# A change to a kernel

A Trainium2 kernel in raw Bass for eight cores. Each change is traced through the code before it is run; then its result is given, and at the end why.

## The inputs

The reference program's inputs, by name, type and shape, before any split over the cores:

~~~text
x: float32 [2, 256, 512]
ctx_2048: float32 [2, 4096, 512]
mask_1xSxS2_ff0: float32 [1, 256, 4096]
L0_xattn_Wq: float32 [512, 2048]
L0_xattn_bq: float32 [2048]
L0_xattn_Wk: float32 [512, 512]
L0_xattn_bk: float32 [512]
L0_xattn_Wv: float32 [512, 512]
L0_xattn_bv: float32 [512]
L0_xattn_Wo: float32 [2048, 512]
L0_xattn_qn_w: float32 [128]
L0_xattn_kn_w: float32 [128]
L0_attn_wq: float32 [512, 512]
L0_attn_wk: float32 [512, 512]
L0_attn_wv: float32 [512, 512]
L0_attn_wo: float32 [512, 512]
L0_attn_lambda_q1: float32 [16]
L0_attn_lambda_k1: float32 [16]
L0_attn_lambda_q2: float32 [16]
L0_attn_lambda_k2: float32 [16]
L0_attn_subln_w: float32 [32]
L0_ffn_w_gate_up: float32 [4096, 512]
L0_ffn_w_proj: float32 [512, 2048]
~~~

## The kernel

This version passes the check below. Parts that the changes do not touch are left out, as marked.

~~~python
from contextlib import ExitStack
import concourse.bass as bass
from concourse import mybir
F32 = mybir.dt.float32
F32R = mybir.dt.float32r
BF16 = mybir.dt.bfloat16
ALU = mybir.AluOpType
ACT = mybir.ActivationFunctionType
AX = mybir.AxisListType
P = 128
BANK = 512
B, S, D = 2, 256, 512
SE = 4096
NH, NKV, HD = 16, 4, 128
GROUP = NH // NKV
DC = D // P
QT = S // P
# ... lines 18 to 21 left out
PARTS = 4
ER = SE // PARTS
ET = ER // P
ECH = ER // BANK
UNITS = NKV * QT
USC = ECH * GROUP
SCORES = UNITS * USC
STEPS = UNITS * ET
# ... lines 30 to 42 left out
class Memory:
# ... lines 44 to 51 left out
    def sb(self, name, shape, dt=F32):
        return self.ctx.enter_context(self.nc.sbuf_tensor(f"{self.tag}_{name}", shape, dt))
    def ps(self, name, shape=(P, BANK), dt=F32):
        return self.ctx.enter_context(self.nc.psum_tensor(f"{self.tag}_{name}", list(shape), dt))
    def sem(self, name):
        self.sems.append(self.nc.alloc_semaphore(f"{self.tag}_{name}"))
        return self.sems[-1]
def f32(ap):
    return ap.bitcast(F32)
def cross_order():
    order = []
# ... lines 63 to 65 left out
        for what, lag in ternary_lag.items():
# ... lines 67 to 76 left out
    def add(part, text):
        for word in text.split():
            order.append((word[0], part, int(word[1:])))
    exponentials = (0, 1, 3, 4)
    for part in range(PARTS):
        last = part == PARTS - 1
        if part == 0:
            add(part, first)
        if part >= 1:
            add(part, "V3")
        add(part, late)
        for n in range(STEPS):
            u, e = n // ET, n % ET
            if n + LEAD < SCORES:
# ... lines 91 to 100 stand in the diff
                v, due = divmod(n - exponentials[r], ET)
                if due == 0 and 1 <= v + 1 < UNITS:
                    order.append(("E", part, (v + 1) * GROUP + r))
            order.append(("W", part, n))
            if e == ET - 1:
# ... lines 106 to 113 stand in the diff
                order.append(("B", part, u + 1))
            ternary(part * STEPS + n)
            if not last:
                add(part + 1, early.get(n, ""))
            else:
                if e == 4 and u >= 1:
                    order.append(("O", part, u - 1))
                if e == 5 and u >= 1:
                    add(part, "b12" if u == UNITS - 1 else "")
                    order.append(("Z", part, u - 1))
# ... lines 124 to 135 stand in the diff
    order = cross_order()
    with ExitStack() as ctx:
        m = Memory(nc, ctx, "x")
        kT_hi = m.sb("kT_hi", [P, NKV, ER], F32R)
        kT_lo = m.sb("kT_lo", [P, NKV, ER], F32R)
        v_hi = m.sb("v_hi", [P, ET, BANK], F32R)
        v_lo = m.sb("v_lo", [P, ET, BANK], F32R)
        pT_hi = m.sb("pT_hi", [P, 2, BANK], F32R)
# ... lines 144 to 150 stand in the diff
        bv_sb = m.sb("bv", [P, NKV])
        nw = m.sb("nw", [P, 2])
        qscale = m.sb("qscale", [P, 2])
# ... lines 154 to 179 left out
        wq_hi, wq_lo = ((a[:, DC:2 * DC, :], b[:, :, BANK:2 * BANK]) for a, b in ((v_hi, kT_hi), (v_lo, kT_lo)))
        bq_sb = mask_sb.rearrange("p t e -> p (t e)")
        x, xn, qb, qn = (o[:, 2 * i:2 * i + 2] for i in range(4))
# ... lines 183 to 188 stand in the diff
        rs = m.sb("rs", [P, NKV])
        max_old = m.sb("max_old", [P, UNITS, GROUP])
        max_mid = m.sb("max_mid", [P, UNITS, GROUP])
# ... lines 192 to 198 stand in the diff
        tabs = m.sb("tabs", [P, 2, BANK], BF16)
        tsign = m.sb("tsign", [P, 2, BANK], BF16)
        tscale = m.sb("tscale", [P, BANK], BF16)
        tdelta = m.sb("tdelta", [P, BANK], BF16)
        tkeep = m.sb("tkeep", [P, BANK], BF16)
# ... lines 204 to 207 left out
        ps_oT = m.ps("ps_oT")
        ps_k = m.ps("ps_k")
        ps_v = m.ps("ps_v")
        ps_turn = m.ps("ps_turn")
# ... lines 212 to 242 left out
        qT_ps = m.sem("qT_ps")
# ... lines 244 to 259 left out
        kn_done = m.sem("kn_done")
        kT_ps = m.sem("kT_ps")
        kT_hi_done = m.sem("kT_hi_done")
        kT_lo_done = m.sem("kT_lo_done")
# ... lines 264 to 267 left out
        scored = m.sem("scored")
        exp_done = m.sem("exp_done")
        pT_ps = m.sem("pT_ps")
        pT_hi_done = m.sem("pT_hi_done")
# ... lines 272 to 279 stand in the diff
        alpha_done = m.sem("alpha_done")
        total_scaled = m.sem("total_scaled")
        total_done = m.sem("total_done")
# ... lines 283 to 290 stand in the diff
        x1_done = m.sem("x1_done")
        d_small_in = m.sem("d_small_in")
# ... lines 293 to 318 left out
        block = ctx.enter_context(nc.Block())
        def heads(a):
# ... lines 321 to 326 stand in the diff
                if tile < PARTS * ET:
                    if tile >= 2:
# ... lines 329 to 331 left out
            def load_queries(n):
                if n < PARTS * UNITS:
                    sp.wait_ge(s_ps, (n - 1) * USC)
# ... lines 335 to 338 left out
            def load_mask(part):
                if part >= 1:
                    sp.wait_ge(scored, part * SCORES)
# ... lines 342 to 351 left out
            def load_output_weights(pair):
                sp.wait_ge(cT_lo_done, PARTS * ET)
# ... lines 354 to 358 left out
            sp.dma_start(bk_sb[:, :], bk.partition_broadcast(P)).then_inc(bk_in, 16)
# ... lines 360 to 365 left out
            def load_query_bias(g):
                cols = slice(g * BANK, (g + 1) * BANK)
                sp.dma_start(bq_sb[:, cols], bq[cols].partition_broadcast(P)).then_inc(bq_in, 16)
# ... lines 369 to 373 left out
            sp.dma_start(bv_sb[:, :], bv).then_inc(bv_in, 16)
# ... lines 375 to 383 left out
            for what, part, i in order:
# ... lines 385 to 393 left out
                elif what == "S" and i % USC == USC - 1:
# ... lines 395 to 397 left out
                    if i == SCORES - 1 and part == PARTS - 1:
                        sp.wait_ge(scored, PARTS * SCORES)
                        sp.dma_start(dw[0], ins["dweights"][0]).then_inc(dw_in[0], 16)
# ... lines 401 to 409 left out
                elif what == "Qg":
                    sp.wait_ge(tr_done, i + 1)
                    sp.dma_start(ternary_dram[i], tr[:, i % 2, :]).then_inc(t_stored[i % 2], 16)
# ... lines 413 to 419 stand in the diff
                    sp.wait_ge(pT_ps, PARTS * STEPS - ET)
                    for k in (1, 2):
                        sp.dma_start(dw[k], ins["dweights"][k]).then_inc(dw_in[k], 16)
# ... lines 423 to 425 left out
        def _(pe):
            turn_free = []
            v_free = []
            def wait_free(free, sem, count):
                for waited in free:
                    pe.wait_ge(*waited)
                free[:] = [(sem, count)]
# ... lines 433 to 448 left out
            for what, part, i in order:
# ... lines 450 to 471 left out
                elif what == "Y":
# ... lines 473 to 480 left out
                    last.then_inc(qT_ps, 1)
                elif what == "K":
# ... lines 483 to 487 left out
                    if part * ET + i >= 1:
                        pe.wait_ge(ssq_done, part * ET + i)
                    project(part * ET + i, ps_k, 0, k_ps)
                elif what == "V":
                    wait_free(v_free, v_lo_done, part * ET + i + 1)
                    project(part * ET + i, ps_v, 1, v_ps)
                elif what == "x":
                    tile = part * ET + i
                    pe.wait_ge(kn_done, tile + 1)
                    wait_free(turn_free, kT_lo_done, tile + 1)
# ... lines 498 to 501 left out
                elif what == "S":
# ... lines 503 to 509 left out
                    if u == 0:
                        pe.wait_ge(kT_lo_done, part * ET + (c + 1) * (ET // ECH))
                    if n >= 2:
                        pe.wait_ge(scored, n - 1)
# ... lines 514 to 518 left out
                elif what == "T":
                    n, u, e = part * STEPS + i, i // ET, i % ET
                    if e == 0:
                        pe.wait_ge(exp_done, (part * UNITS + u + 1) * GROUP)
# ... lines 523 to 530 left out
                elif what == "W":
# ... lines 532 to 534 left out
                    if u == 0:
                        pe.wait_ge(v_lo_done, part * ET + e + 1)
                    if e == 0 and n >= 1:
                        pe.wait_ge(oT_done, part * UNITS + u)
                    for k, (v, w) in enumerate(((v_hi, pT_hi), (v_lo, pT_hi), (v_hi, pT_lo))):
# ... lines 540 to 565 stand in the diff
                    pe.wait_ge(w_lo_done, 2 * DC + (g + 1) * GROUP)
                    if i < QT:
                        pe.wait_ge(ssq_done, PARTS * ET)
# ... lines 569 to 576 left out
                elif what == "b":
                    pe.wait_ge(scored, PARTS * SCORES)
                    for _ in range(i):
                        nc.tensor.matmul(ps_s[1][:, 0:P], ident16[:, :], ident16[:, :], start=True, stop=True)
                elif what == "h":
                    pe.wait_ge(d_xn_done, i + 1)
                    pe.wait_ge(scored, PARTS * SCORES)
                    if i >= 1:
                        pe.wait_ge(d_xT_done, i)
                    for c in range(DC):
                        last = nc.tensor.transpose(ps_s[0][:, c * P:(c + 1) * P], d_xn[:, i, c * P:(c + 1) * P],
                                                   ident[:, :])
                    last.then_inc(d_xT_ps, 1)
# ... lines 590 to 596 stand in the diff
                            last = nc.tensor.matmul(d_ps_q[i][:, j * ROWS:(j + 1) * ROWS],
                                                    dw[0][:, c, a * P:(a + 1) * P], d_xT[:, c, 0:ROWS],
                                                    start=(c == 0), stop=(c == DC - 1))
                    last.then_inc(d_q_ps, 1)
                elif what == "k":
                    pe.wait_ge(d_xT_done, i + 1)
                    pe.wait_ge(dw_in[1], 16)
                    pe.wait_ge(pT_lo_done, PARTS * STEPS)
                    pe.wait_ge(d_qm_done, DC)
                    for a in range(DC):
                        for c in range(DC):
                            last = nc.tensor.matmul(d_ps_k[i][:, a * P:(a + 1) * P], dw[1][:, c, a * P:(a + 1) * P],
                                                    d_xT[:, c, i * P:(i + 1) * P], start=(c == 0), stop=(c == DC - 1))
                    last.then_inc(d_k_ps, 1)
# ... lines 611 to 617 stand in the diff
                    last.then_inc(d_v_ps, 1)
        @block.scalar
        def _(act):
            def split(slot):
                for c in range(DC):
                    act.wait_ge(w_in[slot][c], 16)
                    nc.scalar.copy(w_hi[slot][:, c, :], w_raw[slot][:, c, :]).then_inc(w_hi_done, 1)
            for what, part, i in order:
                if what == "M":
                    split(i)
                elif what == "D":
                    for t in range(QT):
                        act.wait_ge(xT_ps, t + 1)
                        nc.scalar.copy(pT_hi[:, t, :], ps_pT[t][:, :]).then_inc(xT_hi_done, 1)
                elif what == "w":
# ... lines 633 to 635 left out
                    for c in range(DC):
                        nc.scalar.copy(wq_hi[i % 2][:, c, :], wq_raw[(i + 1) % NKV][:, c, :]).then_inc(wq_hi_done, 1)
                elif what == "G":
                    act.wait_ge(qb_done, i + 1)
                    if i >= 2:
                        act.wait_ge(qT_ps, i - 1)
# ... lines 642 to 648 left out
                elif what == "Y":
                    act.wait_ge(qT_ps, i + 1)
# ... lines 651 to 663 left out
                elif what == "V":
                    tile = part * ET + i
                    act.wait_ge(v_ps, tile + 1)
                    if part >= 1:
                        act.wait_ge(pv_done, part * STEPS - ET + i + 1)
                    nc.scalar.copy(v_hi[:, i, :], ps_v[:, :]).then_inc(v_hi_done, 1)
                elif what == "X":
# ... lines 671 to 674 left out
                    nc.scalar.copy(kT_hi[:, :, i * P:(i + 1) * P],
                                   ps_turn[:, :].rearrange("p (g n) -> p g n", g=NKV)).then_inc(kT_hi_done, 1)
                elif what == "E":
                    u, r = i // GROUP, i % GROUP
                    unit = part * UNITS + u
                    act.wait_ge(scored, part * SCORES + u * USC + USC - GROUP + r + 1)
                    if unit >= 2:
                        act.wait_ge(total_done, unit - 1)
                    nc.scalar.activation(p[:, u % 2, r, :], p[:, u % 2, r, :], ACT.Exp,
# ... lines 684 to 694 stand in the diff
                    act.wait_ge(pT_ps, n + 1)
# ... lines 696 to 713 stand in the diff
                        act.wait_ge(tback_done, i - 1)
                    nc.scalar.activation(tabs[:, i % 2, :], tw[:, :], ACT.Abs).then_inc(tabs_done, 1)
# ... lines 716 to 721 stand in the diff
                        act.wait_ge(y_ps, (g - 1) * QT)
                    else:
                        act.wait_ge(v_ps, PARTS * ET)
# ... lines 725 to 736 stand in the diff
                    nc.scalar.activation(lexp, dots, ACT.Exp).then_inc(lexp_done, 1)
                elif what == "h":
                    act.wait_ge(d_xT_ps, i + 1)
                    nc.scalar.copy(d_xT[:, :, i * P:(i + 1) * P], ps_s[0][:, :].rearrange("p (c n) -> p c n", c=DC))\
# ... lines 741 to 749 left out
        def _(dve):
            def split(slot):
                for c in range(DC):
                    dve.wait_ge(w_hi_done, slot * DC + c + 1)
                    nc.vector.tensor_tensor(w_lo[slot][:, c, :], w_raw[slot][:, c, :], f32(w_hi[slot][:, c, :]),
                                            ALU.subtract).then_inc(w_lo_done, 1)
            for what, part, i in order:
# ... lines 757 to 765 left out
                elif what == "N":
                    for t in range(QT):
                        dve.wait_ge(rstd_done, t + 1)
                        nc.vector.tensor_scalar(xn[:, t, :], x[:, t, :], mv[:, t, 0:1], rstd[:, t:t + 1],
                                                ALU.subtract, ALU.mult).then_inc(xn_done, 1)
# ... lines 771 to 775 left out
                elif what == "w":
                    if i >= 2:
                        dve.wait_ge(q_ps, (i - 1) * QT)
                    for c in range(DC):
                        dve.wait_ge(wq_hi_done, i * DC + c + 1)
                        nc.vector.tensor_tensor(wq_lo[i % 2][:, c, :], wq_raw[(i + 1) % NKV][:, c, :],
                                                f32(wq_hi[i % 2][:, c, :]), ALU.subtract).then_inc(wq_lo_done, 1)
                elif what == "G":
# ... lines 784 to 789 left out
                    nc.vector.tensor_tensor(qb[:, slot, :], ps_s[slot][:, :], bq_sb[:, g * BANK:(g + 1) * BANK],
                                            ALU.add).then_inc(qb_done, 1)
                elif what == "Y":
                    if i == 0:
                        dve.wait_ge(nw_in, 32)
                        nc.vector.tensor_tensor(qscale[:, 0:1], nw[:, 0:1], nw[:, 1:2], ALU.mult).then_inc(scale_done, 1)
# ... lines 796 to 808 left out
                elif what == "K":
                    tile = part * ET + i
                    dve.wait_ge(k_ps, tile + 1)
                    if tile >= 1:
                        dve.wait_ge(kn_done, tile)
                    else:
                        dve.wait_ge(bk_in, 16)
                    nc.vector.tensor_tensor(kb[:, :], ps_k[:, :], bk_sb[:, :], ALU.add).then_inc(kb_done, 1)
# ... lines 817 to 830 left out
                elif what == "X":
                    tile = part * ET + i
                    dve.wait_ge(kT_hi_done, tile + 1)
                    nc.vector.tensor_tensor(kT_lo[:, :, i * P:(i + 1) * P],
                                            ps_turn[:, :].rearrange("p (g n) -> p g n", g=NKV),
                                            f32(kT_hi[:, :, i * P:(i + 1) * P]), ALU.subtract).then_inc(kT_lo_done, 1)
                elif what == "S":
                    n, u, c, r = part * SCORES + i, i // USC, i // GROUP % ECH, i % GROUP
                    unit = part * UNITS + u
# ... lines 840 to 846 stand in the diff
                    if unit >= 2 and r == 0:
                        dve.wait_ge(pT_ps, (unit - 2) * ET + (c + 1) * (ET // ECH))
                    if c >= 1:
                        dve.wait_ge(scored, n - GROUP + 1)
                    dve.sem_inc(dve_waited, 1)
                    before, after = (max_old, max_mid) if c == 0 else (max_mid, max_new)
                    nc.vector.tensor_tensor_reduce(
                        out=p[:, u % 2, r, c * BANK:(c + 1) * BANK], in0=ps_s[n % 2][:, :],
# ... lines 855 to 866 stand in the diff
                    dve.wait_ge(pT_hi_done, n + 1)
                    nc.vector.tensor_tensor(pT_lo[:, n % 2, :], ps_pT[n % 2][:, :], f32(pT_hi[:, n % 2, :]),
                                            ALU.subtract).then_inc(pT_lo_done, 1)
# ... lines 870 to 879 left out
                elif what == "P":
                    slot, r = i // GROUP % 2, i % GROUP
# ... lines 882 to 905 stand in the diff
                    dve.wait_ge(tsign_done, PIECES)
                    nc.vector.tensor_reduce(half1, ident[:, :].rearrange("p (j c) -> p j c", c=DH), AX.X, ALU.add)\
                      .then_inc(d_setup, 1)
                    dve.wait_ge(d_setup, 1)
                    nc.vector.tensor_scalar(half, half1, float(DH) ** -0.5, None, ALU.mult).then_inc(d_setup, 1)
# ... lines 911 to 913 left out
                    nc.vector.tensor_tensor(prod, lam[:, 0:4:2, :], lam[:, 1:4:2, :], ALU.mult).then_inc(d_setup, 1)
# ... lines 915 to 917 left out
                    nc.vector.tensor_tensor(ldiff, lexp[:, 1:2], lexp[:, 0:1], ALU.subtract).then_inc(d_setup, 1)
# ... lines 919 to 923 left out
                    nc.vector.tensor_scalar(fold, fold1, factor[:, 0:1], None, ALU.mult).then_inc(d_setup, 1)
                    nc.vector.tensor_scalar(subs, sub, 1.0 - LAMBDA_INIT, None, ALU.mult).then_inc(d_setup, 1)
                elif what == "n":
                    dve.wait_ge(y_ps, UNITS - QT + i + 1)
                    dve.wait_ge(x_again, QT * 16)
                    nc.vector.tensor_tensor(o[:, i, :], ps_y[i][:, :], o[:, QT + i, :], ALU.add).then_inc(x1_done, 1)
# ... lines 930 to 935 left out
                    nc.vector.tensor_scalar(d_xn[:, i, :], o[:, i, :], d_mv[:, i, 0:1], d_rstd[:, i:i + 1],
                                            ALU.subtract, ALU.mult).then_inc(d_xn_done, 1)
                elif what == "m":
                    dve.wait_ge(d_q_ps, i + 1)
                    dve.wait_ge(pT_ps, PARTS * STEPS)
# ... lines 941 to 946 left out
        def _(pool):
            nc.gpsimd.memset(neghalf[:, :], -0.5).then_inc(ready, 1)
            nc.gpsimd.memset(headeps[:, :], HD * 1e-6).then_inc(ready, 1)
            nc.gpsimd.memset(ones[:, :], 1.0).then_inc(ready, 1)
            nc.gpsimd.memset(ident[:, :], 0.0).then_inc(cleared, 1)
            nc.gpsimd.memset(ident16[:, :], 0.0).then_inc(cleared, 1)
            nc.gpsimd.memset(blocks[:, :], 0.0).then_inc(blocks_done, 1)
            pool.wait_ge(cleared, 2)
# ... lines 955 to 961 stand in the diff
            for half in range(2):
                nc.gpsimd.memset(blocks[half * QG:(half + 1) * QG, half * QG:(half + 1) * QG], 1.0)\
                  .then_inc(blocks_done, 1)
            pool.wait_ge(blocks_done, 3)
            pool.wait_ge(ready, 5)
            pool.wait_ge(init_done, 2)
            for what, part, i in order:
                if what == "L":
                    for t in range(QT):
                        pool.wait_ge(mv_done, t + 1)
                        nc.gpsimd.tensor_scalar(veps[:, t:t + 1], mv[:, t, 1:2], LN_EPS, None, ALU.add)\
# ... lines 973 to 976 left out
                elif what == "G":
                    slot = i % 2
                    pool.wait_ge(qssq_done, i + 1)
                    nc.gpsimd.tensor_tensor(qvar[:, :], qssq[:, :], headeps[:, 0:GROUP], ALU.add).then_inc(qvar_done, 1)
                    pool.wait_ge(qvar_done, i + 1)
                    nc.gpsimd.tensor_tensor(qrs[:, :], qvar[:, :], neghalf[:, 0:GROUP], ALU.pow).then_inc(qrs_done, 1)
# ... lines 983 to 992 stand in the diff
                    nc.gpsimd.tensor_tensor(var[:, :], ssq[:, :], headeps[:, 0:NKV], ALU.add).then_inc(var_done, 1)
                    pool.wait_ge(var_done, tile + 1)
# ... lines 995 to 997 left out
                        pool.wait_ge(kT_ps, tile)
                    nc.gpsimd.tensor_tensor(heads(kn[:, :]), heads(kb[:, :]), over_heads(rs[:, :]), ALU.mult)\
# ... lines 1000 to 1029 stand in the diff
                      .then_inc(d_veps_done, 1)
                    pool.wait_ge(d_veps_done, i + 1)
                    nc.gpsimd.tensor_tensor(d_rstd[:, i:i + 1], d_veps[:, i:i + 1], neghalf[:, 0:1], ALU.pow)\
# ... lines 1033 to 1039 left out
                elif what == "Qf":
# ... lines 1041 to 1050 left out
                    nc.gpsimd.tensor_tensor(tr[:, i % 2, :], tdelta[:, :], tkeep[:, :], ALU.mult).then_inc(tr_done, 1)
def tail_stage(nc, ident, ident16, neghalf, ones, x1, spare, diff_inputs, dw_o_dram, dw_o_in, ternary_dram, out, stored):
    kT, v, qm, fold, subs = diff_inputs
    with ExitStack() as ctx:
# ... lines 1055 to 1097 left out
        exp_done = m.sem("exp_done")
# ... lines 1099 to 1146 left out
        def _(sp):
            sp.dma_start(dw_o[:, :, :], dw_o_dram).then_inc(dw_o_in, 16)
            for i in range(4):
                n = GU_PIECES // 4
                sp.dma_start(gu[:, i * n:(i + 1) * n].rearrange("p k c n -> p k (c n)"),
                             ternary_dram[i * n:(i + 1) * n].rearrange("k p n -> p k n")).then_inc(gu_in, 16)
            sp.dma_start(pr[:, :].rearrange("p k c n -> p k (c n)"),
                         ternary_dram[GU_PIECES:PIECES].rearrange("k p n -> p k n")).then_inc(pr_in, 16)
# ... lines 1155 to 1158 left out
        def _(dve):
# ... lines 1160 to 1163 left out
            def turning(n):
                dve.wait_ge(exp_done, n + 1)
                nc.vector.reciprocal(rsum[:, 2 * n:2 * n + 2], sums[:, 2 * n:2 * n + 2]).then_inc(rsum_done, 1)
                dve.wait_ge(rsum_done, n + 1)
                nc.vector.tensor_tensor(turn[:, 2 * n:2 * n + 2, :], fold[:, :].unsqueeze(1)
                                        .to_broadcast([P, 2, ROWS]), rsum[:, 2 * n:2 * n + 2].unsqueeze(2)
                                        .to_broadcast([P, 2, ROWS]), ALU.mult).then_inc(turn_done, 1)
# ... lines 1171 to 1207 left out
            turned = ps_zT[:, 0:DC * ROWS].rearrange("p (c n) -> p c n", c=DC)
# ... lines 1209 to 1256 left out
        def _(act):
# ... lines 1258 to 1288 left out
            def gate(n):
                act.wait_ge(g_ps, n + 1)
                nc.scalar.activation(en[:, n, :], ps_g[n], ACT.Exp, scale=-1.0).then_inc(en_done, 1)
            def parts(n):
                act.wait_ge(h_done, n + 1)
                nc.scalar.copy(hb[0][:, n, :], h[:, n, :]).then_inc(hb_done[0], 1)
                nc.scalar.activation(hsq[:, n, :], h[:, n, :], ACT.Square).then_inc(hsq_done, 1)
                act.wait_ge(hr_done, n + 1)
                nc.scalar.copy(hb[1][:, n, :], hr[:, n, :]).then_inc(hb_done[1], 1)
# ... lines 1298 to 1302 left out
        def _(pe):
            def score(n):
                a = n * 2 // HC
                if n >= 3:
                    pe.wait_ge(exp_done, n - 2)
# ... lines 1308 to 1313 left out
            def transpose(n):
                pe.wait_ge(turn_done, n + 1)
                if n >= 2:
                    pe.wait_ge(cT_done, n - 1)
                for j in range(2):
                    for t in range(QT):
                        k = (j * QT + t) * ROWS
                        last = nc.tensor.matmul(ps_c[n % 2][:, k:k + ROWS], e[:, 2 * n + j, t * P:(t + 1) * P],
                                                turn[:, 2 * n + j, :], start=True, stop=True)
                last.then_inc(cT_ps, 1)
# ... lines 1324 to 1346 left out
            pe.wait_ge(exp_done, PAIRS)
# ... lines 1348 to 1411 left out
def perceiver_layer(nc, ins, out):
    with ExitStack() as ctx:
        m = Memory(nc, ctx, "all")
        ident = m.sb("ident", [P, P])
# ... lines 1416 to 1423 left out
        dw = [mask_sb[:, :, :].rearrange("p t e -> p (t e)")]
        dw += [p[:, 0, i:i + 2, :].rearrange("p r e -> p (r e)") for i in (0, 2)]
        dw = [a.rearrange("p (c n) -> p c n", c=DC) for a in dw]
        dw_in = [m.sem(f"dw_in{i}") for i in range(4)]
        d_qm = p[:, 1, 0:2, :].rearrange("p r e -> p (r e)").rearrange("p (c j n) -> p c j n", c=DC, j=2 * HC)
        d_kT, d_v = (p[:, 1, i, :].rearrange("p (a b) -> p a b", a=a) for i, a in ((2, DC), (3, QT)))
        fold, subs = tw[:, 0:ROWS], tw[:, ROWS:ROWS + 1]
        diff_inputs = (d_kT, d_v, d_qm, fold, subs)
# ... lines 1432 to 1439 stand in the diff
    ins = {name: nc.dram_tensor(f"in_{name}", shape, F32, kind="ExternalInput").ap() for name, shape in shapes.items()}
    out = nc.dram_tensor("out", (ROWS, D), F32, kind="ExternalOutput").ap()
# ... lines 1442 to 1484 left out
~~~

## The check

Each version is built for the chip and then run in the instruction-level simulator with its race detector on. The run must end, and the outputs must be finite and agree with the reference within bounds. A version can fail by a data race, a semaphore race, a deadlock, NaN or inf, wrong values, a read of memory that it has not written, or a refusal by the build. The simulator fills memory that was never written with NaN and refuses most reads of bytes that still belong to an earlier tile.

## Change 1, to the kernel above

~~~diff
--- before.py
+++ after.py
@@ -91,10 +91,6 @@
                 order.append(("S", part, n + LEAD))
             if n + 2 < STEPS:
                 order.append(("T", part, n + 2))
-            if e == (1 if last else 4) and u >= 1:
-                order.append(("j", part, u - 1))
-            if last and e == 4 and u >= 1:
-                order.append(("y", part, u - 1))
             if not last and n in turned_keys:
                 order.append(("x", part + 1, turned_keys[n]))
             for r in range(GROUP):
@@ -106,8 +102,20 @@
                 order.append(("U", part, u))
             if n + 2 < STEPS:
                 order.append(("H", part, n + 2))
-            if e == (1 if last else 4) and u >= 1:
+            if e == 0 and part >= 1:
+                order.append(("a", part, u))
+            if e == 3 and part >= 1:
+                order.append(("R", part, u))
+            if e == (1 if last else 2) and u >= 1 and part >= 1:
                 order.append(("J", part, u - 1))
+            if e == 1 and last:
+                order.append(("r", part, u))
+            if e == 2 and last:
+                order.append(("g", part, u))
+            if e == 5 and last:
+                order.append(("t", part, u))
+            if e == 6 and part >= 1:
+                order.append(("F", part, u))
             if e == 6 and u + 1 < UNITS:
                 order.append(("A", part, u + 1))
             if e == 7 and u + 1 < UNITS:
@@ -124,12 +132,12 @@
                 add(part, {STEPS - 5: "c0", STEPS - 1: "n0"}.get(n, ""))
                 if n in output_weights:
                     order.append(("P", part, output_weights.index(n)))
-        if not last:
-            add(part, "j7 J7")
-    add(PARTS - 1, "b10 j7 J7 b8 h0 b14 q0 y7 O7 q1 Z7 m0 m1 k0 n1 h1 v0 k1 v1")
+        if 1 <= part and not last:
+            add(part, "J7")
+    add(PARTS - 1, "b10 J7 b8 h0 b14 O7 Z7 q0 q1 m0 m1 k0 n1 h1 v0 k1 v1")
     return order
 def cross_attention_stage(nc, ident, ident16, neghalf, headeps, ones, p, mask_sb, o, tw, ins, q_dram, ternary_dram,
-                          dw, dw_in, diff_inputs):
+                          factor_dram, dw, dw_in, diff_inputs):
     d_kT, d_v, d_qm, fold, subs = diff_inputs
     x_dram, context, mask, Wq, bq, Wkv, bk, bv, Wo, ffn_w = (
         ins[n] for n in ("x", "context", "mask", "Wq", "bq", "Wkv", "bk", "bv", "Wo", "ffn_w"))
@@ -144,7 +152,7 @@
         pT_lo = m.sb("pT_lo", [P, 2, BANK], F32R)
         q = m.sb("q", [P, 2, 2, BANK], F32R)
         oT = m.sb("oT", [P, BANK])
-        oN = m.sb("oN", [P, BANK])
+        alphaB = m.sb("alphaB", [P, BANK])
         w_hi = [m.sb(f"w_hi{i}", [P, DC, BANK], F32R) for i in range(2)]
         w_lo = [m.sb(f"w_lo{i}", [P, DC, BANK], F32R) for i in range(2)]
         bk_sb = m.sb("bk", [P, BANK])
@@ -183,6 +191,7 @@
         wo_raw = c_in
         oF_hi, oF_lo = cT_hi[:, 0].rearrange("p c n -> p (c n)"), cT_lo[:, 0].rearrange("p c n -> p (c n)")
         kb = m.sb("kb", [P, BANK])
+        rB = kb
         kn = m.sb("kn", [P, BANK])
         ssq = m.sb("ssq", [P, NKV])
         var = m.sb("var", [P, NKV])
@@ -192,7 +201,6 @@
         max_new = m.sb("max_new", [P, UNITS, GROUP])
         total = m.sb("total", [P, UNITS, GROUP])
         rtotal = m.sb("rtotal", [P, UNITS, GROUP])
-        beta = m.sb("beta", [P, UNITS, GROUP])
         part_sum = m.sb("part_sum", [P, 2, GROUP])
         diff = m.sb("diff", [P, 2, GROUP])
         alpha = m.sb("alpha", [P, 2, GROUP])
@@ -272,8 +280,11 @@
         pT_lo_done = m.sem("pT_lo_done")
         pv_done = m.sem("pv_done")
         oT_done = m.sem("oT_done")
-        oN_ps = m.sem("oN_ps")
-        oN_done = m.sem("oN_done")
+        alpha_stored = [m.sem(f"alpha_stored{i}") for i in range(2)]
+        alphaB_in = m.sem("alphaB_in")
+        rtotal_stored = [m.sem(f"rtotal_stored{i}") for i in range(2)]
+        rB_in = m.sem("rB_in")
+        o_summed = m.sem("o_summed")
         init_done = m.sem("init_done")
         diff_done = m.sem("diff_done")
         max_kept = m.sem("max_kept")
@@ -283,8 +294,6 @@
         o_scaled = m.sem("o_scaled")
         joined = m.sem("joined")
         rtotal_done = m.sem("rtotal_done")
-        beta_done = m.sem("beta_done")
-        oF_ps = m.sem("oF_ps")
         oF_hi_done = m.sem("oF_hi_done")
         oF_lo_done = m.sem("oF_lo_done")
         y_ps = m.sem("y_ps")
@@ -321,6 +330,10 @@
             return a.rearrange("p (h d) -> p h d", d=HD)
         def over_heads(a):
             return a.unsqueeze(2).to_broadcast([P, GROUP, HD])
+        def by_head(a):
+            return a.rearrange("p (h q) -> p h q", h=GROUP)
+        def turned(a):
+            return a.rearrange("p (q h) -> p h q", h=GROUP)
         @block.sync
         def _(sp):
             def load_context(tile):
@@ -413,7 +426,7 @@
                 elif what == "P" and i % 2 == 1 and i + 1 < NH:
                     load_output_weights((i + 1) // 2)
                 elif what == "O" and i == 2 * QT - 1:
-                    sp.wait_ge(oF_ps, 2 * QT)
+                    sp.wait_ge(oF_lo_done, 2 * QT)
                     for t in range(QT):
                         sp.dma_start(o[:, QT + t, :], x_dram[t]).then_inc(x_again, 16)
                 elif what == "T" and part == PARTS - 1 and i == STEPS - ET - 1:
@@ -540,26 +553,11 @@
                         last = nc.tensor.matmul(ps_oT[:, :], v[:, e, g * HD:(g + 1) * HD], w[:, n % 2, :],
                                                 start=(e == 0 and k == 0), stop=(e == ET - 1 and k == 2))
                     last.then_inc(pv_done, 1)
-                elif what == "j":
-                    unit = part * UNITS + i
-                    pe.wait_ge(oT_done, unit + 1)
-                    wait_free(turn_free, oN_done, unit + 1)
-                    for r in range(GROUP):
-                        last = nc.tensor.transpose(ps_turn[:, r * P:(r + 1) * P], oT[:, r * P:(r + 1) * P],
-                                                   ident[:, :])
-                    last.then_inc(oN_ps, 1)
                 elif what == "Qc":
                     pe.wait_ge(tabs_done, i + 1)
                     wait_free(v_free, tscale_done, i + 1)
                     nc.tensor.matmul(ps_v[:, :], blocks[:, :], tabs[:, i % 2, :], start=True, stop=True)\
                       .then_inc(tsum_ps, 1)
-                elif what == "y":
-                    pe.wait_ge(joined, part * UNITS + i + 1)
-                    wait_free(turn_free, oF_lo_done, i + 1)
-                    for r in range(GROUP):
-                        last = nc.tensor.transpose(ps_turn[:, r * P:(r + 1) * P], o[:, i, r * HD:(r + 1) * HD],
-                                                   ident[:, :])
-                    last.then_inc(oF_ps, 1)
                 elif what == "Z":
                     g, t = i // QT, i % QT
                     pe.wait_ge(oF_lo_done, i + 1)
@@ -590,7 +588,7 @@
                 elif what == "q":
                     pe.wait_ge(d_xT_done, 1)
                     pe.wait_ge(dw_in[0], 16)
-                    pe.wait_ge(oT_done, PARTS * UNITS)
+                    pe.wait_ge(o_summed, UNITS)
                     for j in range(2):
                         a = 2 * i + j
                         for c in range(DC):
@@ -611,7 +609,7 @@
                 elif what == "v":
                     pe.wait_ge(d_xT_done, i + 1)
                     pe.wait_ge(dw_in[2], 16)
-                    pe.wait_ge(oF_lo_done, UNITS)
+                    pe.wait_ge(kT_lo_done, PARTS * ET)
                     for c in range(DC):
                         last = nc.tensor.matmul(d_ps_v[i][:, :], d_xT[:, c, i * P:(i + 1) * P], dw[2][:, c, :],
                                                 start=(c == 0), stop=(c == DC - 1))
@@ -684,11 +682,15 @@
                                          bias=max_new[:, u, r:r + 1], scale=-1.0,
                                          accum_out=part_sum[:, u % 2, r:r + 1]).then_inc(exp_done, 1)
                 elif what == "B":
-                    unit = part * UNITS + i
-                    act.wait_ge(diff_done, unit + 1)
-                    if unit >= 2:
-                        act.wait_ge(o_scaled, unit - 1)
-                    nc.scalar.activation(alpha[:, unit % 2, :], diff[:, unit % 2, :], ACT.Exp).then_inc(alpha_done, 1)
+                    if part == 0:
+                        act.wait_ge(scored, (i + 1) * USC)
+                    else:
+                        k = (part - 1) * UNITS + i
+                        act.wait_ge(diff_done, k + 1)
+                        if k >= 2:
+                            act.wait_ge(alpha_stored[k % 2], k // 2 * 16)
+                            act.wait_ge(total_scaled, k - 1)
+                        nc.scalar.activation(alpha[:, k % 2, :], diff[:, k % 2, :], ACT.Exp).then_inc(alpha_done, 1)
                     nc.scalar.copy(max_old[:, i, :], max_new[:, i, :]).then_inc(max_kept, 1)
                 elif what == "H":
                     n = part * STEPS + i
@@ -696,18 +698,16 @@
                     if n >= 2:
                         act.wait_ge(pv_done, n - 1)
                     nc.scalar.copy(pT_hi[:, n % 2, :], ps_pT[n % 2][:, :]).then_inc(pT_hi_done, 1)
-                elif what == "U":
-                    unit = part * UNITS + i
-                    act.wait_ge(pv_done, (unit + 1) * ET)
-                    if unit >= 1:
-                        act.wait_ge(oN_ps, unit)
+                elif what == "U" and part == 0:
+                    act.wait_ge(pv_done, (i + 1) * ET)
+                    act.wait_ge(qT_ps, UNITS)
+                    nc.scalar.copy(o[:, i, :], ps_oT[:, :]).then_inc(oT_done, 1)
+                elif what == "U" and (part < PARTS - 1 or i < UNITS - 1):
+                    k = (part - 1) * UNITS + i
+                    act.wait_ge(pv_done, (part * UNITS + i + 1) * ET)
+                    if k >= 1:
+                        act.wait_ge(joined, k)
                     nc.scalar.copy(oT[:, :], ps_oT[:, :]).then_inc(oT_done, 1)
-                elif what == "J" and part < PARTS - 1:
-                    unit = part * UNITS + i
-                    act.wait_ge(oN_ps, unit + 1)
-                    if unit >= 1:
-                        act.wait_ge(joined, unit)
-                    nc.scalar.copy(oN[:, :], ps_turn[:, :]).then_inc(oN_done, 1)
                 elif what == "Qb":
                     act.wait_ge(tw_in, (i + 1) * 16)
                     if i >= 2:
@@ -716,6 +716,28 @@
                     if i >= 2:
                         act.wait_ge(tkept_done, i - 1)
                     nc.scalar.activation(tsign[:, i % 2, :], tw[:, :], ACT.Sign).then_inc(tsign_done, 1)
+                elif what == "a":
+                    k = (part - 1) * UNITS + i
+                    act.wait_ge(alpha_done, k + 1)
+                    nc.scalar.dma_start(factor_dram[k % 2], alpha[:, k % 2, :]).then_inc(alpha_stored[k % 2], 16)
+                elif what == "R":
+                    k = (part - 1) * UNITS + i
+                    act.wait_ge(alpha_stored[k % 2], (k // 2 + 1) * 16)
+                    if k >= 1:
+                        act.wait_ge(o_scaled, k)
+                    nc.scalar.dma_start(alphaB[:, :], factor_dram[k % 2].rearrange("q h -> (q h)").partition_broadcast(P))\
+                      .then_inc(alphaB_in, 16)
+                elif what == "g":
+                    act.wait_ge(rtotal_done, i + 1)
+                    nc.scalar.dma_start(factor_dram[2 + i % 2], rtotal[:, i, :]).then_inc(rtotal_stored[i % 2], 16)
+                elif what == "t":
+                    act.wait_ge(rtotal_stored[i % 2], (i // 2 + 1) * 16)
+                    if i >= 1:
+                        act.wait_ge(joined, (PARTS - 2) * UNITS + i)
+                    else:
+                        act.wait_ge(kn_done, PARTS * ET)
+                    nc.scalar.dma_start(rB[:, :], factor_dram[2 + i % 2].rearrange("q h -> (q h)").partition_broadcast(P))\
+                      .then_inc(rB_in, 16)
                 elif what == "P":
                     g, r = i // GROUP, i % GROUP
                     if g >= 2:
@@ -725,12 +747,12 @@
                     act.wait_ge(wo_in, (i // 2 + 1) * 16)
                     nc.scalar.copy(w_hi[g % 2][:, r, :], wo_raw[:, i % 2, :]).then_inc(w_hi_done, 1)
                 elif what == "O":
-                    act.wait_ge(oF_ps, i + 1)
+                    act.wait_ge(joined, (part - 1) * UNITS + i + 1)
                     if i >= 1:
                         act.wait_ge(y_ps, i)
                     if i == 0:
                         act.wait_ge(bv_in, 16)
-                    nc.scalar.activation(oF_hi[:, :], ps_turn[:, :], ACT.Identity,
+                    nc.scalar.activation(oF_hi[:, :], o[:, i, :], ACT.Identity,
                                          bias=bv_sb[:, i // QT:i // QT + 1]).then_inc(oF_hi_done, 1)
                 elif what == "c":
                     act.wait_ge(d_setup, 5)
@@ -840,7 +862,7 @@
                     dve.wait_ge(s_ps, n + 1)
                     if i == 0:
                         dve.wait_ge(mask_in, (part + 1) * QT * 16)
-                        dve.wait_ge(init_done, 3)
+                        dve.wait_ge(init_done, 1)
                         dve.wait_ge(wq_lo_done, NKV * DC)
                         if part >= 1:
                             dve.wait_ge(max_kept, part * UNITS)
@@ -855,12 +877,12 @@
                         in1=mask_sb[:, u % QT, c * BANK:(c + 1) * BANK], scale=-1.0,
                         scalar=before[:, u, r:r + 1], op0=ALU.add, op1=ALU.min,
                         accum_out=after[:, u, r:r + 1]).then_inc(scored, 1)
-                elif what == "A":
-                    unit = part * UNITS + i
-                    dve.wait_ge(scored, (unit + 1) * USC)
-                    if unit >= 2:
-                        dve.wait_ge(alpha_done, unit - 1)
-                    nc.vector.tensor_tensor(diff[:, unit % 2, :], max_new[:, i, :], max_old[:, i, :], ALU.subtract)\
+                elif what == "A" and part >= 1:
+                    k = (part - 1) * UNITS + i
+                    dve.wait_ge(scored, (part * UNITS + i + 1) * USC)
+                    if k >= 2:
+                        dve.wait_ge(alpha_done, k - 1)
+                    nc.vector.tensor_tensor(diff[:, k % 2, :], max_new[:, i, :], max_old[:, i, :], ALU.subtract)\
                       .then_inc(diff_done, 1)
                 elif what == "H":
                     n = part * STEPS + i
@@ -882,24 +904,27 @@
                     dve.wait_ge(w_hi_done, 2 * DC + i + 1)
                     nc.vector.tensor_tensor(w_lo[slot][:, r, :], wo_raw[:, i % 2, :], f32(w_hi[slot][:, r, :]),
                                             ALU.subtract).then_inc(w_lo_done, 1)
-                elif what == "U" and part == PARTS - 1:
+                elif what == "r":
                     dve.wait_ge(total_done, part * UNITS + i + 1)
                     nc.vector.reciprocal(rtotal[:, i, :], total[:, i, :]).then_inc(rtotal_done, 1)
                 elif what == "J" and part == PARTS - 1:
-                    unit = part * UNITS + i
-                    dve.wait_ge(rtotal_done, i + 1)
-                    dve.wait_ge(oN_ps, unit + 1)
-                    dve.wait_ge(joined, unit)
-                    nc.vector.tensor_tensor(heads(oN[:, :]), heads(ps_turn[:, :]), over_heads(rtotal[:, i, :]),
-                                            ALU.mult).then_inc(oN_done, 1)
-                    dve.wait_ge(oN_done, unit + 1)
-                    dve.wait_ge(o_scaled, unit + 1)
-                    nc.vector.tensor_tensor(o[:, i, :], o[:, i, :], oN[:, :], ALU.add).then_inc(joined, 1)
+                    k = (part - 1) * UNITS + i
+                    dve.wait_ge(o_scaled, k + 1)
+                    if i < UNITS - 1:
+                        dve.wait_ge(oT_done, part * UNITS + i + 1)
+                        nc.vector.tensor_tensor(o[:, i, :], oT[:, :], o[:, i, :], ALU.add).then_inc(o_summed, 1)
+                    else:
+                        dve.wait_ge(pv_done, PARTS * STEPS)
+                        nc.vector.tensor_tensor(o[:, i, :], ps_oT[:, :], o[:, i, :], ALU.add).then_inc(o_summed, 1)
+                    dve.wait_ge(o_summed, i + 1)
+                    dve.wait_ge(rB_in, (i + 1) * 16)
+                    nc.vector.tensor_tensor(by_head(o[:, i, :]), by_head(o[:, i, :]), turned(rB[:, :]), ALU.mult)\
+                      .then_inc(joined, 1)
                 elif what == "O":
                     dve.wait_ge(oF_hi_done, i + 1)
                     if i == 0:
                         dve.wait_ge(bv_in, 16)
-                    nc.vector.scalar_tensor_tensor(oF_lo[:, :], ps_turn[:, :], bv_sb[:, i // QT:i // QT + 1],
+                    nc.vector.scalar_tensor_tensor(oF_lo[:, :], o[:, i, :], bv_sb[:, i // QT:i // QT + 1],
                                                    f32(oF_hi[:, :]), ALU.add, ALU.subtract).then_inc(oF_lo_done, 1)
                 elif what == "c":
                     dve.wait_ge(scored, PARTS * SCORES)
@@ -955,7 +980,6 @@
             for a in (ident, ident16):
                 nc.gpsimd.affine_select(out=a[:, :], in_=a[:, :], compare_op=ALU.not_equal, fill=1.0, base=0,
                                         pattern=[[-1, P]], channel_multiplier=1).then_inc(ready, 1)
-            nc.gpsimd.memset(total[:, :, :], 0.0).then_inc(init_done, 1)
             nc.gpsimd.memset(max_old[:, :, :], HUGE).then_inc(init_done, 1)
             pool.wait_ge(blocks_done, 1)
             pool.wait_ge(init_done, 2)
@@ -983,10 +1007,6 @@
                     pool.wait_ge(qrs_done, i + 1)
                     nc.gpsimd.tensor_tensor(heads(qn[:, slot, :]), heads(qb[:, slot, :]), over_heads(qrs[:, :]),
                                             ALU.mult).then_inc(qn_done, 1)
-                elif what == "I":
-                    pool.wait_ge(qT_ps, UNITS)
-                    nc.gpsimd.memset(o[:, :, :], 0.0).then_inc(init_done, 1)
-                    pool.wait_ge(init_done, 3)
                 elif what == "K":
                     tile = part * ET + i
                     pool.wait_ge(ssq_done, tile + 1)
@@ -1000,30 +1020,30 @@
                       .then_inc(kn_done, 1)
                 elif what == "B":
                     unit = part * UNITS + i
-                    pool.wait_ge(alpha_done, unit + 1)
-                    nc.gpsimd.tensor_tensor(total[:, i, :], total[:, i, :], alpha[:, unit % 2, :], ALU.mult)\
+                    if part == 0:
+                        pool.wait_ge(exp_done, (unit + 1) * GROUP)
+                        nc.gpsimd.tensor_copy(total[:, i, :], part_sum[:, i % 2, :]).then_inc(total_done, 1)
+                        continue
+                    k = (part - 1) * UNITS + i
+                    pool.wait_ge(alpha_done, k + 1)
+                    nc.gpsimd.tensor_tensor(total[:, i, :], total[:, i, :], alpha[:, k % 2, :], ALU.mult)\
                       .then_inc(total_scaled, 1)
-                    pool.wait_ge(total_scaled, unit + 1)
+                    pool.wait_ge(total_scaled, k + 1)
                     pool.wait_ge(exp_done, (unit + 1) * GROUP)
                     nc.gpsimd.tensor_tensor(total[:, i, :], total[:, i, :], part_sum[:, i % 2, :], ALU.add)\
                       .then_inc(total_done, 1)
-                elif what == "U" and part == PARTS - 1:
-                    unit = part * UNITS + i
-                    pool.wait_ge(alpha_done, unit + 1)
-                    pool.wait_ge(rtotal_done, i + 1)
-                    nc.gpsimd.tensor_tensor(beta[:, i, :], alpha[:, unit % 2, :], rtotal[:, i, :], ALU.mult)\
-                      .then_inc(beta_done, 1)
-                    pool.wait_ge(beta_done, i + 1)
-                    nc.gpsimd.tensor_tensor(heads(o[:, i, :]), heads(o[:, i, :]), over_heads(beta[:, i, :]), ALU.mult)\
+                elif what == "F":
+                    k = (part - 1) * UNITS + i
+                    pool.wait_ge(alphaB_in, (k + 1) * 16)
+                    if part == 1:
+                        pool.wait_ge(oT_done, i + 1)
+                    nc.gpsimd.tensor_tensor(by_head(o[:, i, :]), by_head(o[:, i, :]), turned(alphaB[:, :]), ALU.mult)\
                       .then_inc(o_scaled, 1)
                 elif what == "J" and part < PARTS - 1:
-                    unit = part * UNITS + i
-                    pool.wait_ge(alpha_done, unit + 1)
-                    nc.gpsimd.tensor_tensor(heads(o[:, i, :]), heads(o[:, i, :]), over_heads(alpha[:, unit % 2, :]),
-                                            ALU.mult).then_inc(o_scaled, 1)
-                    pool.wait_ge(o_scaled, unit + 1)
-                    pool.wait_ge(oN_done, unit + 1)
-                    nc.gpsimd.tensor_tensor(o[:, i, :], o[:, i, :], oN[:, :], ALU.add).then_inc(joined, 1)
+                    k = (part - 1) * UNITS + i
+                    pool.wait_ge(o_scaled, k + 1)
+                    pool.wait_ge(oT_done, part * UNITS + i + 1)
+                    nc.gpsimd.tensor_tensor(o[:, i, :], o[:, i, :], oT[:, :], ALU.add).then_inc(joined, 1)
                 elif what == "n":
                     pool.wait_ge(d_mv_done, i + 1)
                     nc.gpsimd.tensor_scalar(d_veps[:, i:i + 1], d_mv[:, i, 1:2], LN_EPS, None, ALU.add)\
@@ -1432,8 +1452,9 @@
         stored = m.sem("stored")
         q_dram = nc.dram_tensor("q_dram", (UNITS, 2, P, BANK), F32, kind="Internal").ap()
         ternary_dram = nc.dram_tensor("ternary_dram", (PIECES, P, BANK), BF16, kind="Internal").ap()
+        factor_dram = nc.dram_tensor("factor_dram", (4, P, GROUP), F32, kind="Internal").ap()
         cross_attention_stage(nc, ident, ident16, neghalf, headeps, ones, p, mask_sb, o, tw, ins, q_dram,
-                              ternary_dram, dw, dw_in[0:3], diff_inputs)
+                              ternary_dram, factor_dram, dw, dw_in[0:3], diff_inputs)
         tail_stage(nc, ident, ident16, neghalf, ones, o[:, 0:QT], p[:, 0], diff_inputs, ins["dweights"][3], dw_in[3],
                    ternary_dram, out, stored)
 def build_program(nc, shapes):
~~~

### Trace

1. The hunks in order.
- Order builder: `j` and `y` go; `a`, `R`, `r`, `g`, `t` and `F` arrive; `J` now needs `part >= 1`; the tail string changes.
- Signature: `factor_dram` is added.
- Buffers: `oN` becomes `alphaB` ([P, 512] F32 each); `rB = kb`; `beta` goes.
- Semaphores: `oN_ps`, `oN_done`, `beta_done`, `oF_ps` go; `alpha_stored` (2), `alphaB_in`, `rtotal_stored` (2), `rB_in`, `o_summed` come.
- Helpers `by_head` and `turned`; SP's `O` wait moves to `oF_lo_done`.
- PE: `j` and `y` go; `q` waits on `o_summed`, `v` on `kT_lo_done`.
- ACT: `B`, `U`, `J`, `O` are rewritten; four DMA handlers are added.
- DVE: `init_done` wait 3 becomes 1; `A`, `r`, `J`, `O` change.
- Pool: the `total` memset and the `I` memset of `o` go; `B`, `F`, `J` are rewritten.
- `perceiver_layer`: a DRAM tensor (4, P, GROUP).

2. Constants: ET = 1024/128 = 8, ECH = 2, UNITS = 4*2 = 8, USC = 2*4 = 8, SCORES = 64, STEPS = 64, PARTS = 4. Then k = (part-1)*8 + i runs 0..23.

3. Space and legality. `alphaB` matches `oN` in bytes, `beta` frees 128 bytes a partition, and `rB` is an alias, so SBUF does not grow. Semaphores rise by 7 - 4 = 3; the total cannot be formed from the printed lines, and the Trainium skill gives 256 per core. The new Pool operands (`o`, `oT`, `alphaB`) are all SBUF. DVE's last `J` has one PSUM input, `ps_oT`. The added ACT DMAs go between SBUF and DRAM only. No operand here is illegal.

4. Layout of the factors. `oT` is [d, (h q)]. `alpha[:, k % 2, :]` is stored as (q, h) and broadcast as "(q h)", and `turned` reads it as `p h q`. Element (h, q) thus meets alpha[q, h]. `ps_oT` has d on partitions, which is what `oF_hi` needs with a per-d `bias=bv_sb`. The removed transposes are accounted for.

5. Does `o` get written before its first multiplication, now that its memset is gone? Part 0 `U` copies `ps_oT` into `o[:, i, :]` after `act.wait_ge(qT_ps, UNITS)`, which keeps the x/xn/qb/qn aliases safe. `F` in part 1 has `pool.wait_ge(oT_done, i + 1)`. Closed. `total` is likewise written by `tensor_copy` in part 0 `B`, after `exp_done`.

6. `oT` counts: part 0 gives 8, parts 1 and 2 reach 24, part 3 gives 7 more, 31 in all. PE `W` for unit u of part 3 waits `oT_done >= 24 + u`, at most 31. Met. `U` for k = 1 waits `joined >= 1`, issued by Pool `J` for k = 0, after `oT` was read; for part 3 `joined` comes from DVE after `o_summed`. Ordered.

7. `alphaB` reuse: `R` for k = 1 waits `o_scaled >= 1`, so `F` has read it. The DRAM slot k % 2 is refilled by `a` for k+2. ACT writes alpha for k+2 after `total_scaled` and `alpha_stored[k % 2]`; the next store follows `R` for k+1, which waits `o_scaled >= k+1`, proving broadcast k landed. `alphaB_in` therefore has one DMA in flight at a time, so counts of 16 are unambiguous.

8. `rB` over `kb`: the first `t` waits `kn_done >= 32`, after Pool's last read of `kb` in `heads(kb[:, :])`. Later ones wait `joined`. Closed.

9. The `init_done` count, since two of its three printed increments were removed. Before, the startup was `memset(total...)` +1, `memset(max_old...)` +1, then `pool.wait_ge(init_done, 2)`; later `I` did `memset(o...)` +1 and waited for 3, as did DVE. After, the only printed increment is `nc.gpsimd.memset(max_old[:, :, :], HUGE).then_inc(init_done, 1)`, giving 1.

10. Were the Pool waits lowered too? The hunk keeps, as unchanged context:
`pool.wait_ge(blocks_done, 1)`
`pool.wait_ge(init_done, 2)`
and a second `pool.wait_ge(init_done, 2)` stands after `pool.wait_ge(ready, 5)`, untouched. Only DVE's wait became `dve.wait_ge(init_done, 1)`. Pool startup by hand: `ready` reaches 3, `cleared` 2, `blocks_done` 1, the two `affine_select` bring `ready` to 5, and `max_old` brings `init_done` to 1. Then Pool asks for 2.

11. Could an increment in an omitted line supply the second? In the old code the printed increments totalled exactly 3, and both Pool and DVE waited for 3 as the complete set. A fourth incrementer would let those waits pass early, before the `o` memset. The diff removes two and adds none. No printed line can raise it to 2, and anything Pool could add sits behind this wait in its own program.

12. Consequence: Pool never reaches the quadrant memsets of `blocks` (`blocks_done` stays 1), nor its loop. `mv_done` never leads to `veps`, so layer norm gets no `rstd`. PE then gets no normalised x and ACT no projections of it. All queues end up waiting.

13. Could something fail earlier? The changed accesses on ACT, DVE and PE all lie in the attention loop or after, which needs scores and hence queries through Pool's `G`. No new access runs before the stall. Step 3 shows no refusal.

14. Weighing: the data paths traced in steps 4 to 8 hold. The `init_done` wait is certain on every schedule, since the count stops at 1 and Pool wants 2 in its startup. The forecast is a hang.

Verdict before the run: it deadlocks (chance of passing: 3 in 100).

### Result

The version deadlocked.

~~~text
DeadlockException: Deadlock detected!
simulate(): machine quiescent with 26 timeline(s) still parked — deadlock:
  core 0 I-10525: parked on SemWait { wait: SyncWait { sync_type: semaphore, id: 185, ant_name: Some("x_init_done"), wait_mode: sem_ge_imm, wait_value: Some(2), wait_reg: None }, receive_overhead_ns: 35 }
  core 0 I-5754: parked on SemWait { wait: SyncWait { sync_type: semaphore, id: 164, ant_name: Some("x_kT_ps"), wait_mode: sem_ge_imm, wait_value: Some(1), wait_reg: None }, receive_overhead_ns: 8 }
[cut]
~~~

## Trying a fix

Steps 9 to 12 found this fault: the message's `x_init_done` wait with `wait_value: Some(2)` is Pool's startup wait, while only the `max_old` memset still increments it. The `x_kT_ps` wait for 1 starves behind it. Both printed Pool waits need count 1; the list is cut.

~~~diff
--- before.py
+++ after.py
@@ -983,5 +983,5 @@
             nc.gpsimd.memset(max_old[:, :, :], HUGE).then_inc(init_done, 1)
             pool.wait_ge(blocks_done, 1)
-            pool.wait_ge(init_done, 2)
+            pool.wait_ge(init_done, 1)
             for half in range(2):
                 nc.gpsimd.memset(blocks[half * QG:(half + 1) * QG, half * QG:(half + 1) * QG], 1.0)\
@@ -989,5 +989,5 @@
             pool.wait_ge(blocks_done, 3)
             pool.wait_ge(ready, 5)
-            pool.wait_ge(init_done, 2)
+            pool.wait_ge(init_done, 1)
             for what, part, i in order:
                 if what == "L":
~~~

The `max_old` memset supplies the single count that both Pool waits and DVE's wait now name, so startup completes. As accumulators, `total` and `o` are first written by part 0's `B` and `U`, so no memset is missed. The remaining risk is a fault hidden by the early hang: the factor DMAs, the `rB` alias or the tail order, partly resting on left-out lines. The counts of steps 5 to 8 hold, so a pass is expected. Chance of passing: 88 in 100.

The patched version passed the check.

The run confirms the cause and the forecast: with both Pool waits at 1 the program ends and passes (not run on a chip). The patch cures the fault, since the deleted memsets need no wait; it gives up nothing of the change, and no further printed place shows the slip. The two edits were tested only together. That `x_kT_ps` starves behind Pool's wait rests partly on left-out lines.

## Why change 1 failed

A greater-or-equal wait is met only if enough increments remain ahead of it; the rule follows from the code and the message. Before the change the memsets of `total` and `max_old` made up the startup count, and the memset of `o` under `I` supplied the third that DVE asked for.

A chip would be harmed too: Pool's queue stops at that wait, and the Trainium skill's page on debugging hangs lists unsatisfiable semaphore waits as a cause (not run).

The trace in hindsight. The forecast of a deadlock was right, and steps 9 to 11 decided it.

Step 12 goes beyond the printed lines. "layer norm gets no `rstd`" and "ACT no projections" rest on left-out lines, and it omits the key path through `kn_done` and `kT_ps`, where the second printed wait is parked. The order of the first steps is left out too. Step 1 is loose in two places that do not bear on the forecast: the diff deletes ACT's `J` handler instead of rewriting it, and Pool's `F` handler is new. The deadlock settles the step 11 doubt about an unseen second increment. The failing run did not reach the code of steps 4 to 8; the patched version carries those lines and passed, which agrees with their conclusions under the check without proving each one.

To carry over. When a change deletes initialising instructions, recount the increments left on their semaphore and compare every wait on it on every engine, the unchanged startup waits included.
